# A change to a kernel

A Trainium2 kernel in raw Bass. Each change is traced through the code before it is run; then its result is given, and at the end why.

## The inputs

From the reference program:

~~~python
kernel_name = 'mk_gnn_resnorm_d2_gnn_r64_b9f274'
~~~

The reference program's inputs, by name, type and shape:

~~~text
x: float32 [100000, 128]
src: int32 [25000]
dst: int32 [25000]
edge_attr_3: float32 [25000, 3]
L0_gnn_W1: float32 [128, 131]
L0_gnn_b1: float32 [128]
L0_gnn_W2: float32 [128, 256]
L1_gnn_Wq: float32 [3, 128, 128]
L1_gnn_bq: float32 [3, 128]
L1_gnn_Wk: float32 [3, 128, 128]
L1_gnn_bk: float32 [3, 128]
L1_gnn_Wv: float32 [3, 128, 128]
L1_gnn_bv: float32 [3, 128]
L1_gnn_Ws: float32 [3, 128, 128]
L1_gnn_bs: float32 [3, 128]
~~~

## The kernel

This version passes the check below. Parts that the changes do not touch are left out, as marked.

~~~python
import numpy as np
import concourse.bass as bass
from concourse import mybir
from concourse.alu_op_type import AluOpType as ALU
from contextlib import ExitStack
FP32 = mybir.dt.float32
BF16 = mybir.dt.bfloat16
I32 = mybir.dt.int32
U8 = mybir.dt.uint8
ACT = mybir.ActivationFunctionType
N_NODES, N_EDGES, D = 100000, 25000, 128
P = 128
J = 4
T = P * J
NT = -(-N_EDGES // T)
NC = NT * J
NS = NC * P
HC = NC // 2
LAYERS = 3
DENSE_TILES = -(-N_NODES // T)
UNROLL = 4
FIRST = -UNROLL
SPLIT = 96
SKIP_AT = LAYERS * (D + 1)
LAST_AT = SKIP_AT + LAYERS * D
NBIAS = LAST_AT + D
BIG = 1.0e30
EPS = 1e-5
SKIP = 1.0e6
def iterations_end(last):
    return UNROLL * -(-(NT + last + 1) // UNROLL)
MAP_LAST, SRC_LAST, DST_LAST, A_LAST, B_LAST = 0, 7, 7, 4, 7
A_EVERY = 4
FIRSTM_AT = (1, 3, 5, 7, NT, NT + 1, NT + 3, NT + 5)
DST_NODES_UNTIL = 44
MAP_NODES = FIRST
SRC_NODES = MAP_NODES + iterations_end(MAP_LAST) - FIRST
DST_NODES = SRC_NODES + iterations_end(SRC_LAST) - FIRST
A_NODES = [DST_NODES + DST_NODES_UNTIL - FIRST + l * (iterations_end(A_LAST) - FIRST) // A_EVERY for l in range(LAYERS)]
def gnn_program(nc, x, xsrc_idx, xdst_idx, slot_ids, dst_pad, wT, w1a, w1b, w2a, w2b,
                wqT, wkT, bq, wv, bv, ws, bs, bs_col, out):
    ctx = ExitStack()
    with ctx:
        def sb(name, shape, dt=FP32):
            return ctx.enter_context(nc.sbuf_tensor(name, shape, dt))
        def pb(name, shape=(P, 512), dt=FP32):
            return ctx.enter_context(nc.psum_tensor(name, list(shape), dt))
        def sem(name):
            return ctx.enter_context(nc.semaphore(name))
        U = [nc.dram_tensor(f"u{l}", (2 * NS, D), FP32).ap() for l in range(LAYERS)]
        msg_d = nc.dram_tensor("msg_d", (NS, D), FP32).ap()
        hs_d = nc.dram_tensor("hs_d", (NS, D), FP32).ap()
        skip_d = nc.dram_tensor("skip_d", (NS, D), FP32).ap()
        map_d = nc.dram_tensor("map_d", (N_NODES, 1), FP32).ap()
        found_d = nc.dram_tensor("found_d", (NT, P, J), FP32).ap()
        srcslot_d = nc.dram_tensor("srcslot_d", (NT, P, J), I32).ap()
        scat_d = nc.dram_tensor("scat_d", (NT, P, J), I32).ap()
        ord_d = nc.dram_tensor("ord_d", (1, NS), U8).ap()
        ident = sb("ident", [P, P])
        one = sb("one", [1, P])
        w1a_s, w2a_s, w2b_s = sb("w1a_s", [P, D]), sb("w2a_s", [P, D]), sb("w2b_s", [P, D])
        w1b_s = sb("w1b_s", [4, D])
        ws_s, wv_s = sb("ws_s", [P, LAYERS, D]), sb("wv_s", [P, LAYERS, D])
        a_s = sb("a_s", [P, LAYERS, D + 1])
        bscol_s = sb("bscol_s", [P, LAYERS])
        biases = sb("biases", [SPLIT, NBIAS], BF16)
        parts = sb("parts", [SPLIT, P], BF16)
        ordrow = sb("ordrow", [P, NS], U8)
        firstm = sb("firstm", [P, NS], U8)
        ordcol = sb("ordcol", [P, NC])
        endcol = sb("endcol", [P, NC])
        logit_c = sb("logit_c", [P, NC])
        alpha_c = sb("alpha_c", [P, NC])
        h = [HC, 2, P]
        nb, notstart, last, notlast = sb("nb", h), sb("notstart", h), sb("last", h), sb("notlast", h)
        va, vb, vc, vd = sb("va", h), sb("vb", h), sb("vc", h), sb("vd", h)
        incol = sb("incol", [HC, 2])
        nostart_row, nb_row, nolast_row = sb("nostart_row", [1, NC]), sb("nb_row", [1, NC]), sb("nolast_row", [1, NC])
        crow = sb("crow", [1, NC + 1])
        fixidx = sb("fixidx", [HC, 2], I32)
        fixrow = sb("fixrow", [HC, 2, D])
        ccol = sb("ccol", [HC, 4])
        xr = sb("xr", [P, 4, J, D])
        xT = sb("xT", [P, 2, T])
        yb = sb("yb", [P, 2, J, D])
        x1 = sb("x1", [P, 4, J, D])
        x1T = sb("x1T", [P, 2, T])
        h1T = sb("h1T", [P, 2, T])
        h2T = sb("h2T", [P, 2, T])
        zb = sb("zb", [P, 4, J, D])
        ob = sb("ob", [P, 2, J, D])
        stat = sb("stat", [P, 2, J, 6])
        mv = sb("mv", [P, 2, 2, J, 2])
        rs, ri = sb("rs", [P, 2, J]), sb("ri", [P, 4, 2, J])
        fbias = sb("fbias", [P, 4, J])
        eps_s = sb("eps_s", [P, 1])
        gi = sb("gi", [P, 4, J], I32)
        gm = sb("gm", [P, 4, J], I32)
        slotv = sb("slotv", [P, 4, J])
        er = sb("er", [P, 4, J, D + 1])
        eT = sb("eT", [P, 2, T])
        ey = sb("ey", [P, 4, J, D])
        e1 = sb("e1", [P, 2, J, D])
        e1T = sb("e1T", [P, 2, T])
        g1T = sb("g1T", [P, 2, T])
        g2T = sb("g2T", [P, 2, T])
        rr = sb("rr", [P, 4, J, D])
        r1, r2 = rr[:, 0:2], rr[:, 2:4]
        mrow = sb("mrow", [P, 2, J, D])
        sel = sb("sel", [P, 2, J, P])
        wt = sb("wt", [4, 2, T])
        found = sb("found", [P, 2, J])
        zcol = sb("zcol", [P, 1])
        di, dp, dn, slot_i = sb("di", h, I32), sb("dp", h, I32), sb("dn", h, I32), sb("slot_i", h, I32)
        ordb = sb("ordb", h, U8)
        idx_all = sb("idx_all", [P, NC], I32)
        slot_all = sb("slot_all", [P, NC])
        wqT_s, wkT_s = sb("wqT_s", [P, LAYERS, D]), sb("wkT_s", [P, LAYERS, D + 1])
        bq_s = sb("bq_s", [P, LAYERS])
        minus = ob.rearrange("p a j f -> p (a j f)")[:, 0:800]
        lg = sb("lg", [P, 2, J])
        junk = sb("junk", [P, J, D + 1])
        estat = sb("estat", [P, J, 6])
        emv = sb("emv", [P, 2, J, 2])
        ers, eri, ebias = sb("ers", [P, J]), sb("eri", [P, 2, J]), sb("ebias", [P, 2, J])
        bank = [pb(f"bank{k}") for k in range(8)]
        s_w, s_b, s_seg, s_mapset, s_id, s_iota = (sem(n) for n in ("s_w", "s_b", "s_seg", "s_mapset", "s_id", "s_iota"))
        skip_in = [sem(f"skip_in{k}") for k in range(4)]
        x_in = [sem(f"x_in{k}") for k in range(4)]
        o_out = [sem(f"o_out{k}") for k in range(2)]
        dA, dB, dC, dD, dE, dF = (sem(f"pe_d{n}") for n in "ABCDEF")
        xT_r, x1T_r, h1T_r, h2T_r = (sem(n) for n in ("xT_r", "x1T_r", "h1T_r", "h2T_r"))
        cN = sem("cN")
        sqN, oN = sem("sqN"), sem("oN")
        KN, KT = 6, 4
        Z, Y, X1 = 1, 2, 5
        block = ctx.enter_context(nc.Block())
        def pipeline(eng, step, last, nodes_from=None, every=1, nodes_until=None, back=10):
            end, block = iterations_end(last), UNROLL * every
            def node_at(i):
                if nodes_from is None or i % every or (nodes_until is not None and i >= nodes_until):
                    return None
                return nodes_from + (i - FIRST) // every
            def stages(i):
                edge = [0 <= i - s < NT for s in range(-2, back + 1)]
                n = node_at(i - i % every)
                return edge + [n is not None and 0 <= n - s < DENSE_TILES for s in range(-3, 11)]
            def run(i, known, turn=0):
                n = node_at(known)
                if n is None:
                    node = (0, 0, lambda s: False)
                else:
                    node = (turn * UNROLL + n if known is not i else n, n % UNROLL, lambda s: 0 <= n - s < DENSE_TILES)
                step(i, known % UNROLL, lambda s: 0 <= known - s < NT, node)
            i = FIRST
            while i < end:
                blocks = 0
                while i + block * (blocks + 1) <= end and all(
                        stages(k) == stages(i) for k in range(i + block * blocks, i + block * (blocks + 1))):
                    blocks += 1
                if blocks > 1:
                    with eng.Fori(0, blocks) as r:
                        for k in range(i, i + block):
                            run(r * block + k, k, r)
                    i += block * blocks
                else:
                    for k in range(i, i + UNROLL):
                        run(k, k)
                    i += UNROLL
        def settle(eng):
            eng.sem_inc(s_passed, 1)
        def after(eng, chain, n):
            if not (isinstance(n, int) and n <= 0):
                eng.wait_ge(chain, n)
        def count(base, t, k=1):
            return t * k + (base + k)
        def slot_count(base, t, u, ring, by=16):
            return (t - u) * (by // ring) + (base + by)
        def node_slots(ring, u):
            return 16 * len(range(u, DENSE_TILES, ring))
        def in_slot(ring, u, phases, by=16):
            return by * phases * len(range(u, NT, ring))
        def bias_rows(at, n, copies):
            return biases[:, at:at + n].unsqueeze(1).broadcast_to([SPLIT, copies, n])
        def node_row(t):
            return t * T if not isinstance(t, int) else min(t * T, N_NODES - T)
        def rows_of(a, r0):
            return a[bass.ds(r0, T), :].rearrange("(p j) f -> p j f", p=P)
        def step_at(i, step):
            return i * KN + (step - KN)
        def node_load(sp, i, u, on):
            if on(-2):
                t, k = i + 2, (u + 2) % 4
                if not isinstance(t, int) or t >= 4:
                    sp.wait_ge(cN, step_at(t - 3, Y))
                sp.dma_start(xr[:, k], rows_of(x, node_row(t))).then_inc(x_in[k], 16)
        def node_store(sp, i, u, on):
            if on(9):
                t, k = i - 9, (u - 9) % 2
                sp.wait_ge(oN, count(0, t))
                if isinstance(t, int) and t == DENSE_TILES - 1:
                    sp.wait_ge(o_out[1 - k], node_slots(2, 1 - k))
                sp.dma_start(rows_of(out, node_row(t)), ob[:, k]).then_inc(o_out[k], 16)
        def node_pe(pe, i, u, on):
            if on(0):
                t, k = i, u % 4
                pe.wait_ge(x_in[k], slot_count(0, t, k, 4))
                if on(5):
                    pe.wait_ge(h1T_r, count(0, i - 5))
                elif on(1):
                    pe.wait_ge(xT_r, count(0, i - 1))
                for j in range(J):
                    mm = nc.tensor.transpose(bank[0][:, j * P:(j + 1) * P], xr[:, k, j, :], ident[:, :])
                mm.then_inc(dA, 1)
            if on(6):
                t, k = i - 6, (u - 6) % 2
                pe.wait_ge(h2T_r, count(0, t))
                pe.wait_ge(x1T_r, count(0, min(i - 4, DENSE_TILES - 1) if isinstance(i, int) else i - 4))
                if on(7) and not on(4):
                    pe.wait_ge(cN, step_at(i - 1, Z))
                nc.tensor.matmul(bank[2][:, :].rearrange("p (j f) -> p j f", j=J), parts[:, :],
                                 bias_rows(LAST_AT, D, J), start=True, stop=False)
# ... lines 223 to 226 left out
            if on(1):
                t, k = i - 1, (u - 1) % 2
                pe.wait_ge(xT_r, count(0, t))
                if on(6):
                    pe.wait_ge(h2T_r, count(0, i - 6))
                elif on(2):
                    pe.wait_ge(cN, step_at(i - 1, Y))
                for j in range(J):
                    mm = nc.tensor.matmul(bank[1][:, j * P:(j + 1) * P], xT[:, k, j * P:(j + 1) * P], w2a_s[:, :],
                                          start=True, stop=True)
                mm.then_inc(dB, 1)
            if on(4):
                t, k = i - 4, u % 2
                pe.wait_ge(x1T_r, count(0, t))
                pe.wait_ge(xT_r, count(0, min(i, DENSE_TILES - 1) if isinstance(i, int) else i))
                if on(5) and not on(0):
                    pe.wait_ge(h1T_r, count(0, t - 1))
                nc.tensor.matmul(bank[0][:, :], ws_s[:, 0, :], x1T[:, k, :], start=True, stop=True).then_inc(dD, 1)
            if on(3):
                t, k = i - 3, (u - 3) % 4
                pe.wait_ge(cN, step_at(t + 2, X1))
                if on(6):
                    pe.wait_ge(cN, step_at(i, Z))
                elif on(4):
                    pe.wait_ge(x1T_r, count(0, i - 4))
                for j in range(J):
                    mm = nc.tensor.transpose(bank[2][:, j * P:(j + 1) * P], x1[:, k, j, :], ident[:, :])
                mm.then_inc(dC, 1)
            if on(5):
                t, k = i - 5, (u - 5) % 2
                pe.wait_ge(h1T_r, count(0, t))
                pe.wait_ge(cN, step_at(min(i, DENSE_TILES) if isinstance(i, int) else i, Y))
                if on(6) and not on(1):
                    pe.wait_ge(h2T_r, count(0, t - 1))
                nc.tensor.matmul(bank[1][:, :], ws_s[:, 1, :], h1T[:, k, :], start=True, stop=True).then_inc(dE, 1)
        def node_x(act, i, u, on):
            if on(0):
                t, k = i, u % 2
                act.wait_ge(dA, count(0, t))
                if on(2):
                    act.wait_ge(dB, count(0, t - 2))
                nc.scalar.activation(xT[:, k, :], bank[0][:, :], ACT.Copy).then_inc(xT_r, 1)
        def node_act(act, i, u, on):
            if on(2) or on(7):
                act.wait_ge(cN, step_at(i, 0))
                root(mv[:, (u - 1) % 2, before(on), :, 1], rs[:, before(on)], sqN)
            if on(4):
                t, k = i - 4, u % 2
                act.wait_ge(dD, count(0, t))
                if on(6):
                    act.wait_ge(dE, count(0, t - 2))
                nc.scalar.activation(h1T[:, k, :], bank[0][:, :], ACT.Relu, bias=bscol_s[:, 0:1]).then_inc(h1T_r, 1)
            if on(3):
                t, k = i - 3, (u - 3) % 2
                act.wait_ge(dC, count(0, t))
                if on(5):
                    act.wait_ge(dD, count(0, t - 2))
                nc.scalar.activation(x1T[:, k, :], bank[2][:, :], ACT.Copy).then_inc(x1T_r, 1)
            if on(5):
                t, k = i - 5, (u - 5) % 2
                act.wait_ge(dE, count(0, t))
                if on(7):
                    act.wait_ge(dF, count(0, t - 2))
                nc.scalar.activation(h2T[:, k, :], bank[1][:, :], ACT.Relu, bias=bscol_s[:, 1:2]).then_inc(h2T_r, 1)
        def node_out(act, i, u, on):
            if on(8):
                t, k = i - 8, u % 2
                act.wait_ge(cN, step_at(i - 1, 5))
                if on(10):
                    act.wait_ge(o_out[k], slot_count(0, t - 2, k, 2))
                for j in range(J):
                    op = nc.scalar.activation(ob[:, k, j, :], zb[:, u % 4, j, :], ACT.Identity,
                                              scale=ri[:, u % 4, 0, j:j + 1], bias=fbias[:, u % 4, j:j + 1])
                op.then_inc(oN, 1)
        def passed(dve, chain, at):
            after(dve, chain, at)
            dve.sem_inc(chain, 1)
        def sums(dve, rows, chain, at):
            after(dve, chain, at)
            for src, st in rows:
                for j in range(J):
                    op = nc.vector.bn_stats(st[:, j, :], src[:, j, :])
            op.then_inc(chain, 1)
        def means(dve, rows, chain, at):
            dve.wait_ge(chain, at)
            settle(dve)
            for st, m in rows:
                for j in range(J):
                    op = nc.vector.bn_aggr(m[:, j, :], st[:, j, :])
            op.then_inc(chain, 1)
        def root(variance, r, done):
            nc.scalar.activation(r, variance, ACT.Sqrt, bias=eps_s[:, 0:1]).then_inc(done, 1)
        def minus_mean(out, m, inv):
            return nc.vector.scalar_tensor_tensor(out, m[:, :, 0], -1.0, inv, ALU.mult, ALU.mult)
        def before(on):
            return slice(0 if on(7) else 1, 2 if on(2) else 1)
        def has_sums(on):
            return on(1) or on(6)
        def had_sums(on):
            return on(2) or on(7)
        def node_zy(dve, i, u, on):
            if not (has_sums(on) or had_sums(on)):
                return
            at = step_at(i, 0)
            after(dve, cN, at - 1)
            if on(6):
                dve.wait_ge(dF, count(0, i - 6))
                if on(10):
                    dve.wait_ge(oN, count(0, i - 10))
                nc.vector.tensor_tensor(zb[:, (u - 6) % 4], bank[2][:, :].rearrange("p (j f) -> p j f", j=J),
                                        x1[:, (u - 6) % 4], ALU.add).then_inc(cN, 1)
            else:
                passed(dve, cN, at)
            if on(1):
                dve.wait_ge(dB, count(0, i - 1))
                nc.vector.scalar_tensor_tensor(yb[:, (u - 1) % 2], bank[1][:, :].rearrange("p (j f) -> p j f", j=J), 0.0,
                                               xr[:, (u - 1) % 4], ALU.max, ALU.add).then_inc(cN, 1)
            else:
                passed(dve, cN, at + 1)
        def node_inv(dve, i, u, on):
            at = step_at(i, 0)
            if had_sums(on):
                dve.wait_ge(sqN, count(0, i - 2))
                nc.vector.reciprocal(ri[:, (u - 7) % 4, before(on)], rs[:, before(on)]).then_inc(cN, 1)
            elif has_sums(on):
                passed(dve, cN, at + 2)
        def node_sums(dve, i, u, on):
            at = step_at(i, 0)
            if has_sums(on):
                sums(dve, [(zb[:, (u - 6) % 4], stat[:, 0])] * on(6) + [(yb[:, (u - 1) % 2], stat[:, 1])] * on(1), cN, at + 2)
            elif had_sums(on):
                passed(dve, cN, at + 3)
        def node_norm(dve, i, u, on):
            at, r = step_at(i, 0), (u - 1) % 2
            if had_sums(on):
                dve.wait_ge(cN, at + 3)
                if on(7):
                    op = minus_mean(fbias[:, (u - 7) % 4], mv[:, r, 0], ri[:, (u - 7) % 4, 0])
                if on(2):
                    for j in range(J):
                        op = nc.vector.tensor_scalar(x1[:, (u - 2) % 4, j, :], yb[:, u % 2, j, :], mv[:, r, 1, j, 0:1],
                                                     ri[:, (u - 7) % 4, 1, j:j + 1], ALU.subtract, ALU.mult)
                op.then_inc(cN, 1)
            elif has_sums(on):
                passed(dve, cN, at + 4)
        def node_means(dve, i, u, on):
            at, r = step_at(i, 0), u % 2
            if has_sums(on):
                means(dve, [(stat[:, 0], mv[:, r, 0])] * on(6) + [(stat[:, 1], mv[:, r, 1])] * on(1), cN, at + 4)
            elif had_sums(on):
                passed(dve, cN, at + 5)
        def edge_inv(dve, s, k, i, u, on, chain, at, roots):
            if on(s + 1):
                dve.wait_ge(e_sq, count(roots, i - s - 1))
                nc.vector.reciprocal(eri[:, (u - s - 1) % 2], ers[:, :]).then_inc(chain, 1)
            elif on(s):
                passed(dve, chain, at + k)
        def edge_sums(dve, s, k, i, u, on, chain, at, src):
            if on(s):
                sums(dve, [(src, estat)], chain, at + k)
            elif on(s + 1):
                passed(dve, chain, at + k + 1)
        def edge_means(dve, s, k, i, u, on, chain, at):
            if on(s):
                means(dve, [(estat, emv[:, (u - s) % 2])], chain, at + k + 2)
            elif on(s + 1):
                passed(dve, chain, at + k + 3)
        def edge_minus_mean(dve, s, k, i, u, on, chain, at):
            r = (u - s - 1) % 2
            if on(s + 1):
                dve.wait_ge(chain, at + k + 1)
                minus_mean(ebias[:, r], emv[:, r], eri[:, r]).then_inc(chain, 1)
            elif on(s):
                passed(dve, chain, at + k + 2)
        def edge_rows(a, t, base=0):
            return a[bass.ds(t * T + base, T), :].rearrange("(j p) f -> p j f", p=P)
        i_in = [sem(f"i_in{k}") for k in range(4)]
        m_out = [sem(f"m_out{k}") for k in range(4)]
        g_in = [sem(f"g_in{k}") for k in range(4)]
        f_in = [sem(f"f_in{k}") for k in range(2)]
        f_out = [sem(f"f_out{k}") for k in range(2)]
        w_in = [sem(f"w_in{k}") for k in range(2)]
        S_out = [[sem(f"S_out{n}{k}") for k in range(2)] for n in range(4)]
        s_e, s_a, s_v = ([sem(f"S_{w}{n}") for n in range(m)] for w, m in (("pe", 8), ("act", 7), ("dve", 1)))
        ti_in = [sem(f"ti_in{k}") for k in range(4)]
        tg_in = [sem(f"tg_in{k}") for k in range(4)]
        rows_in = [sem(f"rows_in{k}") for k in range(4)]
        t_out = [sem(f"t_out{k}") for k in range(2)]
        t_e, t_v = ([sem(f"T_{w}{n}") for n in range(3)] for w in ("pe", "dve"))
        t_a = sem("t_a")
        ai_in = [sem(f"ai_in{k}") for k in range(4)]
        ag_in = [sem(f"ag_in{k}") for k in range(4)]
        ah_out = [sem(f"ah_out{k}") for k in range(4)]
        as_out = [sem(f"as_out{k}") for k in range(2)]
        a_e, a_v = ([sem(f"A_{w}{n}") for n in range(m)] for w, m in (("pe", 3), ("dve", 2)))
        a_a = sem("a_a")
        b_out = [sem(f"b_out{k}") for k in range(2)]
        b_e, b_v = ([sem(f"B_{w}{n}") for n in range(m)] for w, m in (("pe", 2), ("dve", 3)))
        b_a = sem("b_a")
        bi_in = [sem(f"bi_in{k}") for k in range(4)]
        s_tail, s_row, s_crow, s_col, s_chain = (sem(n) for n in ("s_tail", "s_row", "s_crow", "s_col", "s_chain"))
        s_lt, s_exp, s_al, s_at, s_arg = (sem(n) for n in ("s_lt", "s_exp", "s_al", "s_at", "s_arg"))
        s_p0, s_p1, s_p2, s_ordout, s_ordin, s_scout = (sem(n) for n in ("s_p0", "s_p1", "s_p2", "s_ordout", "s_ordin", "s_scout"))
        s_prep, s_fixi, s_fixg, s_fixw, s_fd, s_fc, s_fo, s_wt = (sem(n) for n in (
            "s_prep", "s_fixi", "s_fixg", "s_fixw", "s_fd", "s_fc", "s_fo", "s_wt"))
        s_fin = [sem(f"s_fin{k}") for k in range(2)]
        s_vl = sem("s_vl")
        s_passed = sem("s_passed")
        e_sq = sem("e_sq")
        e_o = sem("e_o")
        a_k = sem("a_k")
        def chunk_rows(v):
            return v.rearrange("p (j f) -> p j f", j=J)
        def wait_all(eng, pairs):
            for s, n in pairs:
                eng.wait_ge(s, n)
        node_end = [(o_out[k], node_slots(2, k)) for k in range(2)]
        prep_end = [(s_w, 160), (s_p0, 2), (s_ordin, 16), (s_scout, 16), (s_mapset, 16)]
        map_end = [(m_out[k], in_slot(4, k, 1, 64)) for k in range(4)]
        src_end = [(q[k], in_slot(2, k, 1)) for q in S_out for k in range(2)] + [(s_prep, len(FIRSTM_AT))]
        dst_end = [(q[k], in_slot(2, k, 1)) for q in (t_out, f_out) for k in range(2)]
        def nodes_seen(l):
            if l == LAYERS - 1:
                return node_end
            n = A_NODES[l + 1] - 1
            return [(xT_r, n + 1), (x1T_r, n - 2), (h1T_r, n - 3), (h2T_r, n - 4), (oN, n - 7), (cN, step_at(n, KN))]
        def a_end(l):
            return ([(ah_out[k], in_slot(4, k, l + 1)) for k in range(4)]
                    + [(as_out[k], in_slot(2, k, l + 1)) for k in range(2)]
                    + [(a_v[0], 5 * NT * (l + 1))] + nodes_seen(l))
        def b_end(l):
            return ([(b_out[k], in_slot(2, k, l + 1)) for k in range(2)] + [(b_v[1], 4 * NT * (l + 1))]
                    if l < LAYERS - 1 else [])
        def select(t, k, weight, done, chunks=range(J)):
            for j in chunks:
                cols = bass.ds(t * T + j * P, P)
                c = bass.ds(t * J + j, 1)
                if weight is None:
                    op = nc.vector.tensor_scalar(sel[:, k, j, :], ordrow[:, cols], ordcol[:, c], None, ALU.is_equal)
                else:
                    op = nc.vector.tensor_scalar(sel[:, k, j, :], ordrow[:, cols], ordcol[:, c], weight[:, c],
                                                 ALU.is_equal, ALU.mult)
            if j == J - 1:
                op.then_inc(done, 1)
        def carry(dve, t, k, j, ps, chain, at):
            after(dve, chain, at + j)
            before = g1T[:, k, j * P - 1:j * P] if j else g1T[:, 1 - k, T - 1:T]
            if isinstance(t, int) and t == 0 and j == 0:
                before = zcol[:, :]
            nc.vector.scalar_tensor_tensor(g1T[:, k, j * P:(j + 1) * P], firstm[:, bass.ds(t * T + j * P, P)],
                                           before, ps[:, j * P:(j + 1) * P], ALU.mult, ALU.add).then_inc(chain, 1)
        def over_chunks_dve(dve, q, kind, a, b, o):
            rev = kind == "back"
            ops = (ALU.add, ALU.max) if kind == "max" else (ALU.mult, ALU.add)
            first = -BIG if kind == "max" else 0.0
            coef = {"max": nb_row, "add": nostart_row, "back": nolast_row}[kind]
            def within(initial):
                for k in range(2):
                    w = slice(None, None, -1) if rev else slice(None)
                    op = nc.vector.tensor_tensor_scan(o[:, k, w], a[:, k, w], b[:, k, w],
                                                      incol[:, k:k + 1] if initial is None else initial, *ops)
                return op
            within(first).then_inc(s_tail, 1)
            nc.vector.memset(crow[:, NC:NC + 1] if rev else crow[:, 0:1], first).then_inc(s_chain, 1)
            dve.wait_ge(s_row, q + 1)
            ends = bank[6][0:1, 0:NC]
            if rev:
                nc.vector.tensor_tensor_scan(crow[:, NC - 1::-1], coef[:, ::-1], ends[:, ::-1], first, *ops).then_inc(s_crow, 1)
            else:
                nc.vector.tensor_tensor_scan(crow[:, 1:NC + 1], coef[:, :], ends, first, *ops).then_inc(s_crow, 1)
            dve.wait_ge(s_col, q + 1)
            nc.vector.tensor_copy(incol[:, :], bank[7][0:HC, 0:2]).then_inc(s_chain, 1)
            dve.wait_ge(s_chain, 3 * q + 2)
            within(None).then_inc(s_chain, 1)
            dve.wait_ge(s_chain, 3 * q + 3)
        def over_chunks_pe(pe, q, kind, o):
            rev = kind == "back"
            pe.wait_ge(s_tail, q + 1)
            if q:
                pe.wait_ge(s_crow, q)
            e = 0 if rev else P - 1
            for k in range(2):
                mm = nc.tensor.matmul(bank[6][0:1, k * HC:(k + 1) * HC], o[:, k, e:e + 1], ident[0:HC, 0:HC],
                                      start=True, stop=True)
            mm.then_inc(s_row, 1)
            pe.wait_ge(s_crow, q + 1)
            pe.wait_ge(s_chain, 3 * q + 1)
            f = 1 if rev else 0
            for k in range(2):
                mm = nc.tensor.matmul(bank[7][0:HC, k:k + 1], crow[0:1, f + k * HC:f + (k + 1) * HC], one[0:1, 0:1],
                                      start=True, stop=True)
            mm.then_inc(s_col, 1)
        def ends_view(shift):
            return bass.AP(dst_pad.tensor, shift, [[P, HC], [HC * P, 2], [1, P]])
        bias_raw = sel.rearrange("p a j e -> p (a j e)")[0:SPLIT, 0:NBIAS]
        bias_rest = rr.rearrange("p a j e -> p (a j e)")[0:SPLIT, 0:NBIAS]
        bq_wide = x1[:, 0].rearrange("p j f -> p (j f)")[:, 0:LAYERS * SPLIT]
        @block.sync
        def _(sp):
            for a, b in ((w1a_s, w1a), (w1b_s, w1b), (w2a_s, w2a), (w2b_s, w2b)):
                sp.dma_start(a[:, :], b).then_inc(s_w, 16)
            for a, b in ((ws_s, ws), (wv_s, wv), (wqT_s, wqT), (wkT_s, wkT)):
                sp.dma_start(a[:, :, :], b).then_inc(s_w, 16)
            sp.dma_start(bq_s[:, :], bq).then_inc(s_w, 16)
            sp.dma_start(bscol_s[:, :], bs_col).then_inc(s_w, 16)
            for a, shift in ((dp, 0), (di, 1), (dn, 2)):
                sp.dma_start(a[:, :, :], ends_view(shift)).then_inc(s_seg, 16)
            sp.dma_start(slot_all[:, :].rearrange("p (t j) -> p t j", j=J),
                         slot_ids.rearrange("t p j -> p t j")).then_inc(s_seg, 16)
            sp.dma_start(bias_raw[:, SKIP_AT:LAST_AT], bass.AP(bs.tensor, 0, [[0, SPLIT], [1, LAYERS * D]])).then_inc(s_b, 16)
            sp.dma_start(bias_rest[:, 0:LAYERS * D], bass.AP(bv.tensor, 0, [[0, SPLIT], [1, LAYERS * D]])).then_inc(s_b, 16)
            sp.wait_ge(s_p0, 1)
            sp.dma_start(map_d.rearrange("(p n) o -> p (n o)", p=125), minus[0:125, :]).then_inc(s_mapset, 16)
            sp.wait_ge(s_p1, 1)
            sp.dma_start(bass.AP(ord_d.tensor, 0, [[P, HC], [HC * P, 2], [1, P]]), ordb[:, :, :]).then_inc(s_ordout, 16)
            sp.wait_ge(s_ordout, 16)
            sp.dma_start(ordrow[:, :], bass.AP(ord_d.tensor, 0, [[0, P], [1, NS]])).then_inc(s_ordin, 16)
            sp.wait_ge(s_p2, 1)
            sp.dma_start(scat_d.rearrange("t p j -> p t j"),
                         idx_all[:, :].rearrange("p (t j) -> p t j", j=J)).then_inc(s_scout, 16)
            wait_all(sp, prep_end)
            def map_step(i, u, on, node):
                node_load(sp, *node)
                if on(-2):
                    t, k = i + 2, (u + 2) % 4
                    if not isinstance(t, int) or t >= 4:
                        sp.wait_ge(m_out[k], slot_count(0, t - 4, k, 4, 64))
                        settle(sp)
                    sp.dma_start(gi[:, k, :], scat_d[bass.ds(t, 1)].rearrange("o p j -> p (o j)")).then_inc(i_in[k], 16)
                    sp.dma_start(slotv[:, k, :], slot_ids[bass.ds(t, 1)].rearrange("o p j -> p (o j)")).then_inc(i_in[k], 16)
                node_store(sp, *node)
            pipeline(sp, map_step, MAP_LAST, MAP_NODES)
            wait_all(sp, map_end)
            def src_step(i, u, on, node):
                node_load(sp, *node)
                if on(-2):
                    t, k = i + 2, (u + 2) % 4
                    if not isinstance(t, int) or t >= 4:
                        sp.wait_ge(g_in[k], slot_count(0, t - 4, k, 4, 64))
                        settle(sp)
                    sp.dma_start(gi[:, k, :], xsrc_idx[bass.ds(t, 1)].rearrange("o p j -> p (o j)")).then_inc(
                        i_in[k], 16)
                if on(0):
                    t, k = i, u % 2
                    if on(2):
                        sp.wait_ge(s_e[1], count(0, t - 2))
                        settle(sp)
                    sp.dma_start(wt[:, k, :], wT[:, bass.ds(t * T, T)]).then_inc(w_in[k], 16)
                if on(2):
                    t, k = i - 2, u % 2
                    sp.wait_ge(s_a[1], count(0, t))
                    settle(sp)
                    sp.dma_start(edge_rows(msg_d, t), mrow[:, k]).then_inc(S_out[0][k], 16)
                if on(3):
                    t, k = i - 3, (u - 3) % 2
                    sp.wait_ge(s_v[0], (i - 2) * 5 + 4)
                    settle(sp)
                    sp.dma_start(edge_rows(U[0], t, NS), e1[:, k]).then_inc(S_out[1][k], 16)
                if on(6):
                    t, k = i - 6, u % 2
                    sp.wait_ge(s_a[4], count(0, t))
                    settle(sp)
                    sp.dma_start(edge_rows(U[1], t, NS), r1[:, k]).then_inc(S_out[2][k], 16)
                if on(7):
                    t, k = i - 7, (u - 7) % 2
                    sp.wait_ge(s_a[6], count(0, t))
                    settle(sp)
                    sp.dma_start(edge_rows(U[2], t, NS), r2[:, k]).then_inc(S_out[3][k], 16)
                node_store(sp, *node)
            pipeline(sp, src_step, SRC_LAST, SRC_NODES)
            wait_all(sp, src_end)
            def dst_step(i, u, on, node):
                node_load(sp, *node)
                if on(-2):
                    t, k = i + 2, (u + 2) % 4
                    if not isinstance(t, int) or t >= 4:
                        sp.wait_ge(tg_in[k], slot_count(0, t - 4, k, 4, 128))
                        settle(sp)
                    sp.dma_start(gi[:, k, :], xdst_idx[bass.ds(t, 1)].rearrange("o p j -> p (o j)")).then_inc(
                        ti_in[k], 16)
                    sp.dma_start(gm[:, k, :], xsrc_idx[bass.ds(t, 1)].rearrange("o p j -> p (o j)")).then_inc(
                        ti_in[k], 16)
                    if not isinstance(t, int) or t >= 4:
                        sp.wait_ge(t_e[1], count(0, t - 4))
                        settle(sp)
                    sp.dma_start(rr[:, k], edge_rows(msg_d, t)).then_inc(rows_in[k], 16)
                if on(2):
                    t, k, k4 = i - 2, u % 2, (u - 2) % 4
                    sp.wait_ge(tg_in[k4], slot_count(0, t, k4, 4, 128))
                    settle(sp)
                    sp.dma_start(found_d[bass.ds(t, 1)].rearrange("o p j -> p (o j)"), found[:, k, :]).then_inc(
                        f_out[k], 16)
                if on(7):
                    t, k = i - 7, (u - 7) % 2
                    sp.wait_ge(e_o, count(0, t))
                    settle(sp)
                    sp.dma_start(edge_rows(U[0], t), e1[:, k]).then_inc(t_out[k], 16)
                node_store(sp, *node)
            pipeline(sp, dst_step, DST_LAST, DST_NODES, nodes_until=DST_NODES_UNTIL)
            wait_all(sp, dst_end)
            sp.dma_start(logit_c[:, :].rearrange("p (t j) -> p t j", j=J), found_d.rearrange("t p j -> p t j")).then_inc(s_fd, 16)
            sp.wait_ge(s_fc, 3)
            sp.dma_start(srcslot_d.rearrange("t p j -> p t j"),
                         idx_all[:, :].rearrange("p (t j) -> p t j", j=J)).then_inc(s_fo, 16)
            sp.wait_ge(s_fo, 16)
            def fix(l):
                sp.wait_ge(s_fixg, 32 * (l + 1))
                for k in range(2):
                    sp.dma_start(bass.AP(U[l].tensor, (k * HC * P + P - 1) * D, [[P * D, HC], [1, D]]),
                                 fixrow[:, k, :]).then_inc(s_fixw, 16)
                sp.wait_ge(s_fixw, 32 * (l + 1))
            for l in range(LAYERS):
                fix(l)
                def a_step(i, u, on, node, l=l):
# ... lines 641 to 669 left out
                    node_store(sp, *node)
                pipeline(sp, a_step, A_LAST, A_NODES[l], A_EVERY, back=6)
                wait_all(sp, a_end(l))
                def b_step(i, u, on, node, l=l):
# ... lines 674 to 696 left out
        def _(gp):
# ... lines 698 to 707 left out
            def map_step(i, u, on, node):
                if on(-1):
                    t, k = i + 1, (u + 1) % 4
                    gp.wait_ge(i_in[k], slot_count(0, t, k, 4, 32))
                    settle(gp)
                    for j in range(J):
                        gp.indirect_dma_start(map_d, bass.IndirectOffsetOnAxis(gi[:, k, j:j + 1], 0), slotv[:, k, j:j + 1],
                                              None, bounds_check=N_NODES - 1, oob_is_err=False).then_inc(m_out[k], 16)
# ... lines 716 to 734 left out
            def dst_step(i, u, on, node):
                if on(1):
# ... lines 737 to 745 left out
                    for j in range(J):
                        gp.indirect_dma_start(er[:, k, j, 0:D], None, x, bass.IndirectOffsetOnAxis(gi[:, k, j:j + 1], 0)
                                              ).then_inc(tg_in[k], 16)
                        gp.indirect_dma_start(found[:, k2, j:j + 1], None, map_d,
                                              bass.IndirectOffsetOnAxis(gm[:, k, j:j + 1], 0)).then_inc(tg_in[k], 16)
            pipeline(gp, dst_step, DST_LAST, DST_NODES, nodes_until=DST_NODES_UNTIL)
            wait_all(gp, dst_end)
            gp.wait_ge(s_fo, 16)
            for l in range(LAYERS):
# ... lines 755 to 758 left out
                def a_step(i, u, on, node, l=l):
                    if on(0):
                        t, k = i, u % 4
                        gp.wait_ge(ai_in[k], slot_count(in_slot(4, k, l), t, k, 4))
                        if not isinstance(t, int) or t >= 4:
                            gp.wait_ge(a_v[0], count(l * NT * 5, t - 4, 5))
                            gp.wait_ge(ah_out[k], slot_count(in_slot(4, k, l), t - 4, k, 4))
                            settle(gp)
                        for j in range(J):
                            gp.indirect_dma_start(er[:, k, j, 0:D], None, U[l],
                                                  bass.IndirectOffsetOnAxis(gi[:, k, j:j + 1], 0)).then_inc(ag_in[k], 16)
                pipeline(gp, a_step, A_LAST, A_NODES[l], A_EVERY, back=6)
                wait_all(gp, a_end(l))
                if l < LAYERS - 1:
                    wait_all(gp, b_end(l))
            def out_step(i, u, on, node):
                if on(7):
                    t, k = i - 7, (u - 7) % 4
                    k2 = (u - 7) % 2
                    gp.wait_ge(bi_in[k], slot_count(0, t, k, 4))
                    gp.wait_ge(e_o, count(NT, t))
                    settle(gp)
                    for j in range(J):
                        gp.indirect_dma_start(out, bass.IndirectOffsetOnAxis(gi[:, k, j:j + 1], 0), e1[:, k2, j, :],
                                              None, bounds_check=N_NODES - 1, oob_is_err=False).then_inc(s_fin[k2], 16)
# ... lines 784 to 786 left out
        def _(pe):
# ... lines 788 to 810 left out
            def src_step(i, u, on, node):
# ... lines 812 to 857 left out
                if on(5):
                    t, k = i - 5, (u - 5) % 2
                    pe.wait_ge(s_a[3], count(0, t))
                    pe.wait_ge(s_a[0], count(0, min(i, NT - 1) if isinstance(i, int) else i))
                    if on(6) and not on(0):
                        pe.wait_ge(s_a[4], count(0, t - 1))
                    for j in range(J):
                        mm = nc.tensor.transpose(bank[3][:, j * P:(j + 1) * P], g1T[:, k, j * P:(j + 1) * P], ident[:, :])
                    mm.then_inc(s_e[5], 1)
                    pe.wait_ge(s_a[1], count(0, min(i - 1, NT - 1) if isinstance(i, int) else i - 1))
                    if on(6) and not on(1):
                        pe.wait_ge(s_a[5], count(0, t - 1))
                    nc.tensor.matmul(bank[4][:, :], ws_s[:, 1, :], g1T[:, k, :], start=True, stop=True).then_inc(s_e[6], 1)
                if on(6):
                    t, k = i - 6, u % 2
                    pe.wait_ge(s_a[5], count(0, t))
                    pe.wait_ge(s_v[0], (min(i - 1, NT - 1) if isinstance(i, int) else i - 1) * 5 + 1)
                    if on(7) and not on(1):
                        pe.wait_ge(s_a[6], count(0, t - 1))
# ... lines 877 to 881 left out
            def dst_step(i, u, on, node):
# ... lines 883 to 901 left out
                if on(3):
# ... lines 903 to 911 left out
                    mm.then_inc(t_e[2], 1)
            pipeline(pe, dst_step, DST_LAST, DST_NODES, nodes_until=DST_NODES_UNTIL)
            wait_all(pe, dst_end)
            for l in range(LAYERS):
                b0 = l * NT
                def a_step(i, u, on, node, l=l, b0=b0):
# ... lines 918 to 928 left out
                    if on(2):
# ... lines 930 to 948 left out
                        mm.then_inc(a_e[2], 1)
                pipeline(pe, a_step, A_LAST, A_NODES[l], A_EVERY, back=6)
                wait_all(pe, a_end(l))
                for k in range(2):
# ... lines 953 to 991 left out
        def _(act):
            def edge_out(k, y):
                for j in range(J):
                    op = nc.scalar.activation(e1[:, k, j, :], y[:, j, :], ACT.Identity,
                                              scale=eri[:, k, j:j + 1], bias=ebias[:, k, j:j + 1])
                op.then_inc(e_o, 1)
            wait_all(act, prep_end)
            def map_step(i, u, on, node):
                node_x(act, *node)
                node_act(act, *node)
                node_out(act, *node)
# ... lines 1003 to 1052 left out
            def dst_step(i, u, on, node):
# ... lines 1054 to 1065 left out
                if on(6):
# ... lines 1067 to 1070 left out
                    edge_out(k, ey[:, (u - 6) % 4])
            pipeline(act, dst_step, DST_LAST, DST_NODES, nodes_until=DST_NODES_UNTIL)
            wait_all(act, dst_end)
            for l in range(LAYERS):
                b0 = l * NT
                def a_step(i, u, on, node, l=l, b0=b0):
# ... lines 1077 to 1090 left out
                    node_out(act, *node)
                pipeline(act, a_step, A_LAST, A_NODES[l], A_EVERY, back=6)
                wait_all(act, a_end(l))
                act.wait_ge(s_arg, l + 1)
                nc.scalar.activation(va[:, :, :], va[:, :, :], ACT.Exp).then_inc(s_exp, 1)
                def b_step(i, u, on, node, l=l, b0=b0):
                    if on(4):
                        t, k = i - 4, u % 2
                        act.wait_ge(b_e[1], count(b0, t))
                        if on(6):
                            act.wait_ge(b_out[k], slot_count(in_slot(2, k, l), t - 2, k, 2))
                        nc.scalar.activation(e1[:, k], chunk_rows(bank[2 + u % 4][:, :]), ACT.Relu).then_inc(b_a, 1)
# ... lines 1103 to 1124 left out
        def _(dve):
            steps = [1]
            def link(op):
                steps[0] += 1
                op.then_inc(s_vl, 1)
                dve.wait_ge(s_vl, steps[0])
# ... lines 1131 to 1187 left out
            def map_step(i, u, on, node):
                for part in (node_zy, node_inv, node_sums, node_norm, node_means):
                    part(dve, *node)
# ... lines 1191 to 1223 left out
            def dst_step(i, u, on, node):
                chain, at = t_v[2], (i - 4) * 5
                def add_carry(j):
                    if on(2):
                        carry(dve, i - 2, u % 2, j, bank[4 + 2 * (u % 2)], t_v[1], (i - 2) * 4)
# ... lines 1229 to 1256 left out
                edge_means(dve, 4, 1, i, u, on, chain, at)
            pipeline(dve, dst_step, DST_LAST, DST_NODES, nodes_until=DST_NODES_UNTIL)
            wait_all(dve, dst_end)
            dve.wait_ge(s_fd, 16)
# ... lines 1261 to 1266 left out
            for l in range(LAYERS):
                b0 = l * NT
                def a_step(i, u, on, node, l=l, b0=b0):
# ... lines 1270 to 1292 left out
                    if l == LAYERS - 1 and on(3):
# ... lines 1294 to 1297 left out
                        nc.vector.tensor_tensor(mrow[:, k], chunk_rows(bank[6][:, :]), ey[:, k4], ALU.add).then_inc(a_k, 1)
                pipeline(dve, a_step, A_LAST, A_NODES[l], A_EVERY, back=6)
                wait_all(dve, a_end(l))
                dve.wait_ge(s_lt, l + 1)
# ... lines 1302 to 1319 left out
                    def add_carry(j):
                        if on(2):
                            carry(dve, i - 2, u % 2, j, bank[u % 2], b_v[1], (i - 2) * 4 + b0 * 4)
# ... lines 1323 to 1339 left out
def kernel(**inputs):
# ... lines 1341 to 1346 left out
    def tiles(v):
        return _np.ascontiguousarray(v.reshape(NT, J, P).transpose(0, 2, 1))
    src, dst = get["src"], get["dst"]
    fill = _np.zeros(pad, _np.int32)
# ... lines 1351 to 1374 left out
    for name, a in arrays.items():
        a = _np.ascontiguousarray(a)
        given[f"in_{name}"] = a
        args[name] = nc.dram_tensor(f"in_{name}", a.shape, _mybir.dt.from_np(a.dtype), kind="ExternalInput").ap()
    args["out"] = nc.dram_tensor("out_rows", (N_NODES, D), _mybir.dt.float32, kind="ExternalOutput").ap()
    gnn_program(nc, **args)
    return _run(nc, [given], core_ids=[0]).results[0]["out_rows"]
~~~

## The check

Each version is built for the chip and then run in the instruction-level simulator with its race detector on. The run must end, and the outputs must be finite and agree with the reference within bounds. A version can fail by a data race, a semaphore race, a deadlock, NaN or inf, wrong values, a read of memory that it has not written, or a refusal by the build. The simulator fills memory that was never written with NaN and refuses most reads of bytes that still belong to an earlier tile. The race detector takes semaphore waits and drains, with what follows from them, as order. Queue order serves between TensorE's matmuls and transposes, except in the row-tile case below; on another engine it does not order a compute instruction's write after an earlier compute instruction's read, whatever the distance. It also counts as data races, when nothing orders them, two engines on one PSUM bank and 32-partition quadrant, reads included; two matmuls from different row tiles of one tiling mode into one bank and quadrant; and two Pool instructions in which different Q7 cores both read or both write the same 16 partitions, the cores being counted from each operand's start partition. A wait on an engine's compute instruction covers its earlier compute instructions. Most reads of SBUF or PSUM bytes last written under another tensor's name are refused, padding included.

## Change 1, to the kernel above

~~~diff
--- before.py
+++ after.py
@@ -32,7 +32,7 @@
 MAP_LAST, SRC_LAST, DST_LAST, A_LAST, B_LAST = 0, 7, 7, 4, 7
 A_EVERY = 4
 FIRSTM_AT = (1, 3, 5, 7, NT, NT + 1, NT + 3, NT + 5)
-DST_NODES_UNTIL = 44
+DST_NODES_UNTIL = 56
 MAP_NODES = FIRST
 SRC_NODES = MAP_NODES + iterations_end(MAP_LAST) - FIRST
 DST_NODES = SRC_NODES + iterations_end(SRC_LAST) - FIRST
~~~

### Trace

1. The diff has one hunk: `DST_NODES_UNTIL` goes from 44 to 56. It feeds `nodes_until=` in every engine's dst pipeline and the three values in `A_NODES`. Through those it reaches `nodes_seen(l)`, hence `a_end(l)`. Node buffers xr, xT, yb, x1, zb, ob, banks 0-2 and semaphores `xT_r`, `x1T_r`, `h1T_r`, `h2T_r`, `oN`, `cN` are touched in timing only. No shape changes.

2. Constants: T = 512, NT = 49, `DENSE_TILES = -(-N_NODES // T)` = 196. `iterations_end` gives 52 (map), 60 (src and dst), 56 (a). So MAP_NODES = -4, SRC_NODES = 52, DST_NODES = 52 + 60 + 4 = 116. `A_NODES` is 116 + U + 4 + l*60//4: before 164, 179, 194; after 176, 191, 206.

3. Is the node sequence still contiguous? In dst, n = 116 + i + 4, so i = -4..55 gives 116..175; layer 0 starts at 176 and, with `A_EVERY` 4 and i = -4..52, covers 176..190; layer 1 covers 191..205; layer 2 covers 206..220. No node iteration is skipped or repeated.

4. Do the dst loops still have equal stages? Edge stages are constant for i = 10..46, so blocks 12..43 form one hardware loop of 8 trips, while 44..55 are unrolled. In those, n = 164..175 and n + 3 ≤ 178 < 196, so every node stage is on. Slot n % 4 equals i % 4, because 120 is a multiple of 4. The last block, 56..59, has no nodes. The loop shape closes.

5. Could the extra dst node steps collide with edge work? `node_load` for n = 164 waits `step_at(163 + 2 - 0, ...)`-style, in exact form `sp.wait_ge(cN, step_at(t - 3, Y))` with t = 166, which is `step_at(163, Y)`. It is the same wait as at i = 43, with t one lower. Node tiles and banks 0-2 are reached through the same node functions and waits there. Parts of `dst_step` are left out, but nothing printed adds a new sharer in trips 44..55.

6. Layer 0 then waits `a_end(0)`, which includes `nodes_seen(0)` with n = 191 - 1 = 190: `xT_r` 191, `x1T_r` 188, `h1T_r` 187, `h2T_r` 186, `oN` 183, `cN` `step_at(190, 6)` = 1140. Node 190 has all stages on, so tiles up to 190, 187, 186, 185 and 182 give exactly those counts. That is met.

7. What does layer 1 wait for? `n = A_NODES[l + 1] - 1` with l = 1 gives 205. The list becomes `(xT_r, n + 1)` = 206, `x1T_r` 203, `h1T_r` 202, `h2T_r` 201, `oN` 198, `cN` `step_at(205, 6)` = 1230. Before the change n was 193, so the targets were 194, 191, 190, 189, 186 and 1158.

8. What can those semaphores reach? `node_x` issues `.then_inc(xT_r, 1)` only under `if on(0)`, that is 0 ≤ n < 196: 196 increments in total. The node functions for x1T, h1T and h2T are likewise guarded by `on(3)`, `on(4)`, `on(5)`, and `node_out` by `on(8)`: 196 each, `op.then_inc(oN, 1)` being one per tile.

9. `cN`: `node_zy` returns when neither `has_sums` nor `had_sums` holds, and the latest active step is `on(7)` at n = 202. Its six increments end at `step_at(202, 6)` = 1212. At n = 203..205 nothing is added, so 1230 is not reached.

10. Could an unprinted increment supply the ten missing `xT_r` counts? Parts of `a_step` and `src_step` are left out. Yet `node_pe` waits `count(0, t)` on `xT_r` as an exact per-tile count, and `nodes_seen(0)` matches it exactly. Extra increments would be needed on six separate counters at once. The printed guards give 196.

11. Who hangs? After `pipeline(..., A_NODES[l], ...)` each engine runs `wait_all(..., a_end(l))`. At l = 1 SP, Pool, PE, Activation and Vector each stop at a wait of 206 on a counter that holds 196. Later node stages cannot help: layer 2 starts at n = 206, where n - 8 = 198 is already out of range.

12. Final tiles in layer 1 otherwise drain in order: `node_store` of tile 195 falls at n = 204, inside 191..205, with its own wait on `o_out[1 - k]`. Output coverage is therefore not the fault.

13. Forecast: the early phases and layer 0 run as before, and no printed line orders less than it did. The layer 1 boundary then asks `nodes_seen(1)` for counts above the 196 tiles that exist, since it has no clamp to `DENSE_TILES`. This is certain on every schedule, so the run is expected to stop with all engines waiting.

Verdict before the run: it deadlocks (chance of passing: 3 in 100).

### Result

The version deadlocked.

~~~text
DeadlockException: Deadlock detected!
simulate(): machine quiescent with 5 timeline(s) still parked — deadlock:
  The program has branches, so an instruction said to be still to come may never run.
  Core 0: PL is stuck at I-7436 (EventSemaphore): xT_r (Sem122) is 196 and must be >= 206. Everything found on this core that adds to it has run; ACT I-21265 (Activation, kernel.py:268) is the last in program order.
  Core 0: SP is stuck at I-3374 (EventSemaphore, just before kernel.py:681): xT_r (Sem122) is 196 and must be >= 206. Everything found on this core that adds to it has run; ACT I-21265 (Activation, kernel.py:268) is the last in program order.
  Core 0: ACT is stuck at I-21623 (EventSemaphore, just before kernel.py:1095): xT_r (Sem122) is 196 and must be >= 206. Everything found on this core that adds to it has run; ACT I-21265 (Activation, kernel.py:268) is the last in program order.
  Core 0: DVE is stuck at I-30312 (EventSemaphore, just before kernel.py:1303): xT_r (Sem122) is 196 and must be >= 206. Everything found on this core that adds to it has run; ACT I-21265 (Activation, kernel.py:268) is the last in program order.
  Core 0: PE is stuck at I-15994 (EventSemaphore, just before kernel.py:953): xT_r (Sem122) is 196 and must be >= 206. Everything found on this core that adds to it has run; ACT I-21265 (Activation, kernel.py:268) is the last in program order.
~~~

## Trying a fix

Steps 7 to 9 found it: SP, PL, PE, ACT and DVE all need `xT_r` 206 but hold 196. The later targets in that list overshoot too, so every target in `nodes_seen` needs a cap: 196 for the tile counters, and `step_at(202, KN)` = 1212 for `cN`.

~~~diff
--- before.py
+++ after.py
@@ -450,5 +450,7 @@
                 return node_end
             n = A_NODES[l + 1] - 1
-            return [(xT_r, n + 1), (x1T_r, n - 2), (h1T_r, n - 3), (h2T_r, n - 4), (oN, n - 7), (cN, step_at(n, KN))]
+            tiles_seen = [(s, min(n - back, DENSE_TILES))
+                          for s, back in ((xT_r, -1), (x1T_r, 2), (h1T_r, 3), (h2T_r, 4), (oN, 7))]
+            return tiles_seen + [(cN, step_at(min(n, DENSE_TILES + 6), KN))]
         def a_end(l):
             return ([(ah_out[k], in_slot(4, k, l + 1)) for k in range(4)]
~~~

At layer 1 the targets become 196 for the five tile counters and 1212 for `cN`, exactly their final values, so the waits end and still cover all node work. Layer 0 keeps its targets for n = 190. Layer 2 has no node stage on and waits for `node_end`, which tile 195's store at n = 204 completes. The remaining risk is a hazard in left-out lines of layer 2, which the deadlock could hide. Chance of passing: 88 in 100.

The patched version passed the check.

The pass confirms that the capped waits end and that no race or second deadlock hid behind the first in the simulator; the patched version was not run on a chip. The patch cures the fault and keeps 56, with no overlap given up. One phrase of the forecast is too wide: "still cover all node work". None of the six counters counts the stores; `node_end` waits for those on `o_out`, after layer 2.

## Why change 1 failed

The deciding rule is that a wait for more than all the increments a counter can receive never ends. It comes from the code's guards and the message. With 44 the same lines were safe: n was 193, so `nodes_seen(1)` asked for no tile beyond `DENSE_TILES`.

A chip would hang too: the Trainium skill's hang guide lists unsatisfiable semaphore waits as a cause.

The trace in hindsight. The forecast before the run was right. Steps 7 to 9 decided it, and their numbers recount correctly. Step 1 says too little of the six node semaphores with "touched in timing only": the counts that the layer boundaries wait for change too, as step 7 works out.

Step 5 has one false expression, "`step_at(163 + 2 - 0, ...)`-style": the first argument is 163, since t is 166 and the wait is `step_at(t - 3, Y)`. The same sentence puts it right. Its claim that nothing printed adds a new sharer left the unprinted lines of `dst_step` unchecked; the patched version, which keeps all of those trips, passed. Step 10 likewise argued around left-out lines; the message settles it, since everything found that adds to `xT_r` has run. The result also confirms step 11: all five engines stopped at the same wait.

To carry over. When a change shifts where a pipelined phase starts, recompute every boundary wait derived from that start and compare it with the total increments that the guarded stages can give, especially where the start passes the last tile.
